# Packed weight loads, a different first group-norm finish, and reordered prologue work in a convolution and scan kernel

A Trainium2 kernel in Tile, reviewed for correctness before it was run.

## The reference

~~~python
import numpy as np
import jax
import jax.numpy as jnp
def _softmax(x, axis=-1):
    return jax.nn.softmax(x, axis=axis)
def _gelu(x):
    return jax.nn.gelu(x, approximate=True)
def _silu(x):
    return jax.nn.silu(x)
def _sigmoid(x):
    return jax.nn.sigmoid(x)
def _layernorm(x, axis=-1, eps=1e-5):
    m = jnp.mean(x, axis=axis, keepdims=True)
    v = jnp.var(x, axis=axis, keepdims=True)
    return (x - m) / jnp.sqrt(v + eps)
def _scatter_add(tgt, idx, src, axis=0):
    return tgt.at[idx].add(src)
def _segment_sum(src, seg, n):
    return jax.ops.segment_sum(src, seg, n)
kernel_name = 'mk_conv_preact_d1_conv_nchw128_efc484'
def setup_inputs(seed: int = 0):
    np.random.seed(seed)
    _w = jnp.asarray
    def _rec_inputs():
        import jax
        import jax.numpy as jnp
        _gk = jax.random.key(seed)
        x = -0.0001732 + 1 * jax.random.normal(jax.random.fold_in(_gk, 1), (4, 128, 96, 96), jnp.float32)
        return x
    x = _rec_inputs()
    def _L0_conv_setup():
        import jax, jax.numpy as jnp
        import numpy as np
        from jax import lax
        B, DIM, H, W = (4, 128, 96, 96)
        HID, MH, G, K = (256, 32, 4, 5)
        DMIN, DMAX = (0.999, 0.9999)
        def _grouped1x1(x, w, b, g):
            Bb, C, L = x.shape
            O = w.shape[0]
            y = jnp.einsum('goc,bgcl->bgol', w.reshape(g, O // g, C // g), x.reshape(Bb, g, C // g, L)).reshape(Bb, O, L)
            return y if b is None else y + b[None, :, None]
        def _conv1x1(x, w, b=None):
            y = jnp.einsum('oc,bcl->bol', w, x)
            return y if b is None else y + b[None, :, None]
        def _scan1d(x, in_proj_w, in_proj_b, dw_w, ssm_in_w, ssm_delta_w, ssm_delta_b, ssm_b_w, ssm_b_b, ssm_c_w, ssm_c_b, ssm_d, ssm_out_w, mix_w, mix_b, out_proj_w, out_proj_b):
            t = _grouped1x1(x, in_proj_w, in_proj_b, G)
            u, gate = (t[:, :HID], t[:, HID:])
            u = jax.nn.silu(u)
            u = lax.conv_general_dilated(u, dw_w, window_strides=(1,), padding=[(K // 2, K // 2)], dimension_numbers=('NCH', 'OIH', 'NCH'), feature_group_count=HID)
            s = _conv1x1(u, ssm_in_w)
            a = DMIN + (DMAX - DMIN) * jax.nn.sigmoid(_conv1x1(u, ssm_delta_w, ssm_delta_b))
            a = jnp.clip(a, 0.0001, 0.9999)
            bb = jnp.tanh(_conv1x1(u, ssm_b_w, ssm_b_b))
            cc = jnp.tanh(_conv1x1(u, ssm_c_w, ssm_c_b))
            prefix = jnp.cumsum(jnp.log(a), axis=-1)
            hst = jnp.exp(prefix) * jnp.cumsum(bb * s * jnp.exp(-prefix), axis=-1)
            u = u + _conv1x1(cc * hst + ssm_d[None, :, None] * s, ssm_out_w)
            u = _grouped1x1(u * jax.nn.sigmoid(gate), mix_w, mix_b, G)
            return _conv1x1(u, out_proj_w, out_proj_b)
        key = jax.random.key(seed)
        ks = jax.random.split(key, 17)
        def rn(k, shape, s=0.05):
            return jax.random.normal(k, shape, dtype=jnp.float32) * s
        return {'x': jax.random.normal(ks[0], (B, DIM, H, W), dtype=jnp.float32), 'in_proj_w': rn(ks[1], (2 * HID, DIM // G)), 'in_proj_b': rn(ks[2], (2 * HID,)), 'dw_w': rn(ks[3], (HID, 1, K)), 'ssm_in_w': rn(ks[4], (MH, HID)), 'ssm_delta_w': rn(ks[5], (MH, HID)), 'ssm_delta_b': rn(ks[6], (MH,)), 'ssm_b_w': rn(ks[7], (MH, HID)), 'ssm_b_b': rn(ks[8], (MH,)), 'ssm_c_w': rn(ks[9], (MH, HID)), 'ssm_c_b': rn(ks[10], (MH,)), 'ssm_d': jnp.ones((MH,), dtype=jnp.float32), 'ssm_out_w': rn(ks[11], (HID, MH)), 'mix_w': rn(ks[12], (HID, HID // G)), 'mix_b': rn(ks[13], (HID,)), 'out_proj_w': rn(ks[14], (DIM, HID)), 'out_proj_b': rn(ks[15], (DIM,)), 'fuse_w': rn(ks[16], (DIM, 4 * DIM)), 'fuse_b': jnp.zeros((DIM,), dtype=jnp.float32)}
    _L0_conv_all = _L0_conv_setup()
    _L0_conv_in = {k: v for k, v in _L0_conv_all.items() if k in ('in_proj_w', 'in_proj_b', 'dw_w', 'ssm_in_w', 'ssm_delta_w', 'ssm_delta_b', 'ssm_b_w', 'ssm_b_b', 'ssm_c_w', 'ssm_c_b', 'ssm_d', 'ssm_out_w', 'mix_w', 'mix_b', 'out_proj_w', 'out_proj_b', 'fuse_w', 'fuse_b', )}
    del _L0_conv_all
    return {
        "x": x,
        "L0_conv_in_proj_w": _L0_conv_in["in_proj_w"],
        "L0_conv_in_proj_b": _L0_conv_in["in_proj_b"],
        "L0_conv_dw_w": _L0_conv_in["dw_w"],
        "L0_conv_ssm_in_w": _L0_conv_in["ssm_in_w"],
        "L0_conv_ssm_delta_w": _L0_conv_in["ssm_delta_w"],
        "L0_conv_ssm_delta_b": _L0_conv_in["ssm_delta_b"],
        "L0_conv_ssm_b_w": _L0_conv_in["ssm_b_w"],
        "L0_conv_ssm_b_b": _L0_conv_in["ssm_b_b"],
        "L0_conv_ssm_c_w": _L0_conv_in["ssm_c_w"],
        "L0_conv_ssm_c_b": _L0_conv_in["ssm_c_b"],
        "L0_conv_ssm_d": _L0_conv_in["ssm_d"],
        "L0_conv_ssm_out_w": _L0_conv_in["ssm_out_w"],
        "L0_conv_mix_w": _L0_conv_in["mix_w"],
        "L0_conv_mix_b": _L0_conv_in["mix_b"],
        "L0_conv_out_proj_w": _L0_conv_in["out_proj_w"],
        "L0_conv_out_proj_b": _L0_conv_in["out_proj_b"],
        "L0_conv_fuse_w": _L0_conv_in["fuse_w"],
        "L0_conv_fuse_b": _L0_conv_in["fuse_b"],
    }
def reference(x, L0_conv_in_proj_w, L0_conv_in_proj_b, L0_conv_dw_w, L0_conv_ssm_in_w, L0_conv_ssm_delta_w, L0_conv_ssm_delta_b, L0_conv_ssm_b_w, L0_conv_ssm_b_b, L0_conv_ssm_c_w, L0_conv_ssm_c_b, L0_conv_ssm_d, L0_conv_ssm_out_w, L0_conv_mix_w, L0_conv_mix_b, L0_conv_out_proj_w, L0_conv_out_proj_b, L0_conv_fuse_w, L0_conv_fuse_b):
    import jax
    import jax.numpy as jnp
    def _L0_conv_ref(x, in_proj_w, in_proj_b, dw_w, ssm_in_w, ssm_delta_w, ssm_delta_b, ssm_b_w, ssm_b_b, ssm_c_w, ssm_c_b, ssm_d, ssm_out_w, mix_w, mix_b, out_proj_w, out_proj_b, fuse_w, fuse_b):
        import jax, jax.numpy as jnp
        import numpy as np
        from jax import lax
        B, DIM, H, W = (4, 128, 96, 96)
        HID, MH, G, K = (256, 32, 4, 5)
        DMIN, DMAX = (0.999, 0.9999)
        def _grouped1x1(x, w, b, g):
            Bb, C, L = x.shape
            O = w.shape[0]
            y = jnp.einsum('goc,bgcl->bgol', w.reshape(g, O // g, C // g), x.reshape(Bb, g, C // g, L)).reshape(Bb, O, L)
            return y if b is None else y + b[None, :, None]
        def _conv1x1(x, w, b=None):
            y = jnp.einsum('oc,bcl->bol', w, x)
            return y if b is None else y + b[None, :, None]
        def _scan1d(x, in_proj_w, in_proj_b, dw_w, ssm_in_w, ssm_delta_w, ssm_delta_b, ssm_b_w, ssm_b_b, ssm_c_w, ssm_c_b, ssm_d, ssm_out_w, mix_w, mix_b, out_proj_w, out_proj_b):
            t = _grouped1x1(x, in_proj_w, in_proj_b, G)
            u, gate = (t[:, :HID], t[:, HID:])
            u = jax.nn.silu(u)
            u = lax.conv_general_dilated(u, dw_w, window_strides=(1,), padding=[(K // 2, K // 2)], dimension_numbers=('NCH', 'OIH', 'NCH'), feature_group_count=HID)
            s = _conv1x1(u, ssm_in_w)
            a = DMIN + (DMAX - DMIN) * jax.nn.sigmoid(_conv1x1(u, ssm_delta_w, ssm_delta_b))
            a = jnp.clip(a, 0.0001, 0.9999)
            bb = jnp.tanh(_conv1x1(u, ssm_b_w, ssm_b_b))
            cc = jnp.tanh(_conv1x1(u, ssm_c_w, ssm_c_b))
            prefix = jnp.cumsum(jnp.log(a), axis=-1)
            hst = jnp.exp(prefix) * jnp.cumsum(bb * s * jnp.exp(-prefix), axis=-1)
            u = u + _conv1x1(cc * hst + ssm_d[None, :, None] * s, ssm_out_w)
            u = _grouped1x1(u * jax.nn.sigmoid(gate), mix_w, mix_b, G)
            return _conv1x1(u, out_proj_w, out_proj_b)
        b_, c, h, w = x.shape
        flat = x.reshape(b_, c, h * w)
        order_v = (np.arange(h)[None, :] * w + np.arange(w)[:, None]).reshape(-1)
        inv_v = np.argsort(order_v)
        seq_h = flat
        seq_v = flat[:, :, order_v]
        seq_all = jnp.concatenate([seq_h, seq_h[:, :, ::-1], seq_v, seq_v[:, :, ::-1]], axis=0)
        y_all = _scan1d(seq_all, in_proj_w, in_proj_b, dw_w, ssm_in_w, ssm_delta_w, ssm_delta_b, ssm_b_w, ssm_b_b, ssm_c_w, ssm_c_b, ssm_d, ssm_out_w, mix_w, mix_b, out_proj_w, out_proj_b)
        y1, y2, y3, y4 = jnp.split(y_all, 4, axis=0)
        h_fwd = y1.reshape(b_, c, h, w)
        h_rev = y2[:, :, ::-1].reshape(b_, c, h, w)
        v_fwd = y3[:, :, inv_v].reshape(b_, c, h, w)
        v_rev = y4[:, :, ::-1][:, :, inv_v].reshape(b_, c, h, w)
        y = jnp.concatenate([h_fwd, h_rev, v_fwd, v_rev], axis=1)
        return jnp.einsum('oc,bchw->bohw', fuse_w, y) + fuse_b[None, :, None, None]
    def _gn(v, G=32, eps=1e-5):
        B_, C_, H_, W_ = v.shape
        g = v.reshape(B_, G, C_ // G, H_, W_)
        m = jnp.mean(g, axis=(2, 3, 4), keepdims=True)
        s = jnp.var(g, axis=(2, 3, 4), keepdims=True)
        return ((g - m) / jnp.sqrt(s + eps)).reshape(v.shape)
    def _ln_c(v, eps=1e-6):
        m = jnp.mean(v, axis=1, keepdims=True)
        s = jnp.var(v, axis=1, keepdims=True)
        return (v - m) / jnp.sqrt(s + eps)
    def _ln_t(v, eps=1e-5):
        m = jnp.mean(v, axis=-1, keepdims=True)
        s = jnp.var(v, axis=-1, keepdims=True)
        return (v - m) / jnp.sqrt(s + eps)
    def _to_tokens(v):
        B_, C_, H_, W_ = v.shape
        return v.reshape(B_, C_, H_ * W_).transpose(0, 2, 1)
    def _from_tokens(t, like):
        B_, C_, H_, W_ = like.shape
        return t.transpose(0, 2, 1).reshape(B_, C_, H_, W_)
    x = x + _L0_conv_ref(_gn(x), L0_conv_in_proj_w, L0_conv_in_proj_b, L0_conv_dw_w, L0_conv_ssm_in_w, L0_conv_ssm_delta_w, L0_conv_ssm_delta_b, L0_conv_ssm_b_w, L0_conv_ssm_b_b, L0_conv_ssm_c_w, L0_conv_ssm_c_b, L0_conv_ssm_d, L0_conv_ssm_out_w, L0_conv_mix_w, L0_conv_mix_b, L0_conv_out_proj_w, L0_conv_out_proj_b, L0_conv_fuse_w, L0_conv_fuse_b)
    return x
~~~

## The kernel before

This version passed the check below.

~~~python
from contextlib import ExitStack
import concourse.bass as bass
import concourse.tile as tile
from concourse import mybir
from concourse._compat import with_exitstack
from concourse.masks import make_identity
F32 = mybir.dt.float32
I32 = mybir.dt.int32
AF = mybir.ActivationFunctionType
ALU = mybir.AluOpType
P = 128
B, DIM, HH, WW = 4, 128, 96, 96
L = HH * WW
HID, MH, K = 256, 32, 5
GN_GROUPS, GN_EPS = 32, 1e-5
DMIN, DMAX = 0.999, 0.9999
PAD = K // 2
R = 4
LN = 16
NS = HH // LN
N = LN * WW // R
M = WW // R
LAG = 6
UB = 8
@with_exitstack
def conv_preact_kernel(
    ctx: ExitStack,
    tc: tile.TileContext,
    xr: bass.AP,
    xs: bass.AP,
    in_wT: bass.AP,
    in_b: bass.AP,
    dw_v: bass.AP,
    dw_c: bass.AP,
    proj_wT: bass.AP,
    proj_b: bass.AP,
    ssm_d: bass.AP,
    ssm_out_wT: bass.AP,
    mix_w: bass.AP,
    mix_b: bass.AP,
    out_w: bass.AP,
    out_b: bass.AP,
    fuse_wT: bass.AP,
    fuse_b: bass.AP,
    out: bass.AP,
):
    nc = tc.nc
    wp = ctx.enter_context(tc.tile_pool(name="weights", bufs=1))
    big = ctx.enter_context(tc.tile_pool(name="big", bufs=1))
    sp = ctx.enter_context(tc.tile_pool(name="stats", bufs=2))
    ps = ctx.enter_context(tc.tile_pool(name="psum", bufs=1, space=bass.MemoryType.PSUM))
    acc = big.tile([P, HH, R, M], F32, name="acc")
    accf = acc.rearrange("p h r m -> p (h r m)")
    x_in = [big.tile([P, R, N + 1], F32, name=f"x_in{s}") for s in range(2)]
    phases = [
        (b, order, dirs)
        for b in range(B)
        for order, dirs in (("V", ((0, 2), (1, 3))), ("H", ((2, 0), (3, 1))))
    ]
    units = []
    for ph, (b, order, dirs) in enumerate(phases):
        for st in range(NS):
            for p in range(R):
                for s in range(2):
                    units.append(
                        {
                            "b": b,
                            "order": order,
                            "lay": dirs[s][0],
                            "dir": dirs[s][1],
                            "st": st,
                            "step": ph * NS + st,
                            "p": p,
                            "s": s,
                            "k": 2 * p + s,
                            "id": f"{ph}_{st}_{p}_{s}",
                        }
                    )
    NU = len(units)
    psum = ps.tile([P, 8, 512], F32, name="psum")
    SSM, TAPS, CONV = 0, 0, (4, 5)
    FRONT = (7, 6, 2, 3)
    GATE = (6, 4, 5, 7)
    W_F, W_R, FREE = 7, 6, 6
    def bank(i):
        return psum[:, i, :]
    def mm(o, col, lhsT, rhs, start, stop):
        r = slice(32 * col, 32 * col + 32)
        nc.tensor.matmul(o[r, : rhs.shape[-1]], lhsT, rhs, start=start, stop=stop,
                         skip_group_check=True)
    gmeans = wp.tile([P, 2, P], F32, name="gmean")
    gmean = gmeans[:, 0, :]
    per = DIM // GN_GROUPS
    nc.gpsimd.memset(gmean, 1.0 / per)
    for base, step, mult in ((0, -per, 1), (per - 1, per, -1)):
        nc.gpsimd.affine_select(
            out=gmean,
            in_=gmean,
            compare_op=ALU.is_ge,
            fill=0.0,
            base=base,
            pattern=[[step, GN_GROUPS], [0, per]],
            channel_multiplier=mult,
        )
    for e in range(2):
        nc.gpsimd.tensor_copy(gmeans[:, 1, bass.ts(e, 64)], gmeans[:, 0, bass.ts(1 - e, 64)])
    gmask = wp.tile([P, 4], F32, name="gmask")
    nc.gpsimd.memset(gmask, 1.0)
    for base, step, mult in ((0, -MH, 1), (MH - 1, MH, -1)):
        nc.gpsimd.affine_select(
            out=gmask,
            in_=gmask,
            compare_op=ALU.is_ge,
            fill=0.0,
            base=base,
            pattern=[[step, 4]],
            channel_multiplier=mult,
        )
    SC = 384
    NSC = L // SC
    stats = {}
    def stats_of(b):
        if b not in stats:
            stats[b] = sp.tile([P, NSC, 6], F32, tag="bn", name=f"bn_{b}")
        return stats[b]
    def stats_finish(b, newton):
        mv = sp.tile([P, 2], F32, tag="mv", name=f"mv_{b}")
        nc.vector.bn_aggr(mv, stats[b].rearrange("p c s -> p (c s)"))
        yield
        pm = bank(FREE)
        nc.tensor.matmul(pm[:, 0:1], gmean, mv[:, 0:1], start=True, stop=True)
        mean = sp.tile([P, 1], F32, tag="mean", name=f"mean_{b}")
        nc.vector.tensor_copy(mean, pm[:, 0:1])
        dev = sp.tile([P, 1], F32, tag="dev", name=f"dev_{b}")
        nc.vector.tensor_sub(dev, mv[:, 0:1], mean)
        ex = sp.tile([P, 1], F32, tag="ex", name=f"ex_{b}")
        nc.vector.scalar_tensor_tensor(ex, dev, dev, mv[:, 1:2], ALU.mult, ALU.add)
        gm4 = sp.tile([P, 4], F32, tag="gm4", name=f"gm4_{b}")
        nc.vector.tensor_scalar_mul(gm4, gmask, mean)
        yield
        pv = bank(FREE)
        for e in range(2):
            nc.tensor.matmul(pv[:, e : e + 1], gmeans[:, e, :], ex, start=True, stop=True)
        var = sp.tile([P, 2], F32, tag="var", name=f"var_{b}")
        nc.vector.tensor_scalar_add(var, pv[:, 0:2], GN_EPS)
        inv = sp.tile([P, 2], F32, tag="inv", name=f"inv_{b}")
        bits = inv.bitcast(I32)
        nc.vector.tensor_single_scalar(bits, var.bitcast(I32), 1, ALU.logical_shift_right)
        nc.vector.tensor_scalar(bits, bits, -1.0, float(0x5F3759DF), ALU.mult, ALU.add)
        err = sp.tile([P, 2], F32, tag="err", name=f"err_{b}")
        for _ in range(3):
            newton.tensor_mul(err, inv, inv)
            newton.tensor_mul(err, err, var)
            newton.tensor_scalar(err, err, -0.5, 1.5, ALU.mult, ALU.add)
            newton.tensor_mul(inv, inv, err)
        yield
        wns = sp.tile([P, 2, P], F32, tag="wn", name=f"wn_{b}")
        for e in range(2):
            nc.vector.tensor_scalar_mul(wns[:, e, :], w_in[:, e, :], inv[:, e : e + 1])
        wn = wns[:, 0, :]
        yield
        pb = bank(FREE)
        nc.tensor.matmul(pb[:, 0:4], wn, gm4, start=True, stop=True)
        for g in range(4):
            for q in range(R):
                mm(pb[:, 4 + g : 5 + g], q, wn[0:32, 32 * g : 32 * g + 32], mean[0:32, :], True, True)
        bn = sp.tile([P, 8], F32, tag="bnorm", name=f"bnorm_{b}")
        nc.vector.tensor_sub(bn, b_in, pb[:, 0:8])
        nc.vector.tensor_scalar_mul(bn[:, 2:4], bn[:, 2:4], 0.5)
        stats[b] = (wns, bn)
    def half(s):
        return slice(64 * s, 64 * s + 64)
    def load_front(step, s, r, q):
        if step * UB < NU:
            un = units[step * UB + s]
            nc.sync.dma_start(
                x_in[s][r, q, :], xs[un["b"], un["lay"], r, q, bass.ds(un["st"] * N, N + 1)]
            )
    def gate_at(un):
        return (un["p"] + PAD) % R, (un["p"] + PAD) // R
    def load_gate(i):
        if i < NU:
            un = units[i]
            q, _ = gate_at(un)
            nc.sync.dma_start(
                x_in[un["s"]][half(1 - un["s"]), q, :],
                xs[un["b"], un["lay"], half(1 - un["s"]), q, bass.ds(un["st"] * N, N + 1)],
            )
    b0 = phases[0][0]
    for c in range(0, NSC, 2):
        nc.sync.dma_start(
            accf[:, bass.ds(c * SC, 2 * SC)], xr[b0, :, bass.ds(c * SC, 2 * SC)]
        )
        for e in (c, c + 1):
            nc.vector.bn_stats(stats_of(b0)[:, e, :], accf[:, bass.ts(e, SC)])
    for s in range(2):
        load_front(0, s, half(s), slice(0, R))
    for i in range(UB):
        load_gate(i)
    def load(src, shape, name, pool=wp):
        t = pool.tile(shape, F32, tag=name, name=name)
        nc.scalar.dma_start(t, src)
        return t
    w_in = load(in_wT, [P, 2, P], "w_in")
    b_in = load(in_b, [P, 8], "b_in")
    w_tap = load(dw_c, [P, K], "w_tap")
    w_proj = load(proj_wT, [P, 2, 4 * MH], "w_proj")
    b_proj = load(proj_b, [P, 2], "b_proj")
    d_sb = load(ssm_d, [P, 1], "d_sb")
    w_so = load(ssm_out_wT, [P, HID], "w_so")
    silu_table = wp.tile([P, 1], F32, name="silu_table")
    nc.gpsimd.memset(silu_table, 0.0)
    nc.scalar.activation(silu_table, silu_table, AF.Silu)
    nc.vector.tensor_scalar_mul(b_proj[64:P, 0:1], b_proj[64:P, 0:1], 0.5)
    nc.vector.tensor_scalar_mul(
        w_proj[:, :, 2 * MH : 3 * MH], w_proj[:, :, 2 * MH : 3 * MH], 0.5
    )
    def less_of(p):
        return 1 if p < 2 else 0
    def less_rows(s, p):
        low = 64 * ((less_of(p) + s + 1) % 2)
        return slice(low, low + 64)
    band = wp.tile([P, 2, R, 4, 32], F32, name="band")
    less = wp.tile([P, R, 4, 32], F32, name="less")
    w_fin = wp.tile([P, 4, 2, P], F32, name="w_fin")
    b_fin = wp.tile([P, 1], F32, name="b_fin")
    with tc.tile_pool(name="prep", bufs=1) as pp:
        w_dw = load(dw_v, [P, 2, 4, 8], "w_dw", pp)
        id32 = pp.tile([P, 32], F32, name="id32")
        ident = pp.tile([P, P], F32, name="ident")
        make_identity(nc, ident)
        for q in range(R):
            r = slice(32 * q, 32 * q + 32)
            nc.gpsimd.tensor_copy(id32[r, :], ident[r, r])
        for s in range(2):
            for p in range(R):
                for k in range(2):
                    r, to = slice(0, P), band[:, s, p]
                    if k == less_of(p):
                        r, to = less_rows(s, p), less[:, p]
                    for g in range(4):
                        m = R * k - p + R - 1
                        nc.gpsimd.tensor_scalar_mul(
                            to[r, g, :], id32[r, :], w_dw[r, s, g, m : m + 1]
                        )
        w_out = load(out_w, [P, HID], "w_out", pp)
        w_fuse = load(fuse_wT, [P, 4, P], "w_fuse", pp)
        b_mix = load(mix_b, [P, 2], "b_mix", pp)
        b_out = load(out_b, [P, 1], "b_out", pp)
        b_fuse = load(fuse_b, [P, 1], "b_fuse", pp)
        w_mix = load(mix_w, [P, 2, P], "w_mix", pp)
        w_of = pp.tile([P, 4, 2, P], F32, name="w_of")
        for d in range(4):
            for j in range(2):
                pt = bank(2 * (d % 4) + j)
                nc.tensor.matmul(
                    pt[:, :P], w_out[:, bass.ts(j, P)], w_fuse[:, d, :], start=True, stop=True
                )
                nc.scalar.copy(w_of[:, d, j, :], pt[:, :P])
        for d in range(4):
            for j in range(2):
                pt = bank(2 * (d % 4) + j)
                nc.tensor.matmul(
                    pt[:, :P], w_mix[:, j, :], w_of[:, d, j, :], start=True, stop=True
                )
                nc.scalar.mul(w_fin[:, d, j, :], pt[:, :P], 0.5)
        pb = bank(0)
        terms = [(w_of[:, d, j, :], b_mix[:, j : j + 1]) for d in range(4) for j in range(2)]
        terms += [(w_fuse[:, d, :], b_out) for d in range(4)]
        for i, (lhsT, rhs) in enumerate(terms):
            nc.tensor.matmul(
                pb[:, 0:1], lhsT, rhs, start=(i == 0), stop=(i == len(terms) - 1)
            )
        nc.scalar.activation(b_fin, pb[:, 0:1], AF.Identity, bias=b_fuse)
    wk = ctx.enter_context(tc.tile_pool(name="work", bufs=2))
    def stats_chunk(b, c):
        t = wk.tile([P, SC], F32, tag="xs", name=f"xs_{b}_{c}")
        nc.sync.dma_start(t, xr[b, :, bass.ts(c, SC)])
        nc.vector.bn_stats(stats_of(b)[:, c, :], t)
    sils = {}
    def front(i, banks):
        step, g = divmod(i, R)
        if step * UB >= NU:
            return
        un = units[step * UB]
        wn, bn = stats[un["b"]]
        if g == 0:
            sils[step] = wk.tile([P, 2, 2, 4, N + 1], F32, tag="sil", name=f"sil_{step}")
        sil = sils[step]
        for s in range(2):
            for j in range(2):
                r = slice(64 * s + 32 * j, 64 * s + 32 * j + 32)
                for c in range(4):
                    m, q = (c, g) if j else (g, (c + 2 * s) % R)
                    mm(bank(banks[2 * s + j]), c, wn[r, s, 32 * m : 32 * m + 32],
                       x_in[s][r, q, :], True, True)
        for s in range(2):
            for j in range(2):
                nc.scalar.activation(
                    sil[:, s, j, g, :],
                    bank(banks[2 * s + j])[:, : N + 1],
                    AF.Silu,
                    bias=bn[:, 1:2] if j else bn[:, 4 + g : 5 + g],
                )
            if g == R - 1:
                for j in range(2):
                    ends = slice(64 * s, 64 * s + 64), slice(64 - 64 * s, P - 64 * s)
                    if un["st"] == 0:
                        r, q = (slice(0, P), slice(0, 2)) if j else (ends[0], slice(0, 4))
                        nc.gpsimd.memset(sil[r, s, j, q, 0:1], 0.0)
                    if un["st"] == NS - 1:
                        r, q = (slice(0, P), slice(2, 4)) if j else (ends[1], slice(0, 4))
                        nc.gpsimd.memset(sil[r, s, j, q, N : N + 1], 0.0)
        for s in range(2):
            load_front(step + 1, s, slice(64 * s + 32, 64 * s + 64), slice(g, g + 1))
        if g == R - 1:
            for s in range(2):
                load_front(step + 1, s, slice(64 * s, 64 * s + 32), slice(0, R))
    def gate(bi, s, j, to):
        un = units[bi]
        q, off = gate_at(un)
        r = slice(64 * (1 - s) + 32 * j, 64 * (1 - s) + 32 * j + 32)
        nc.tensor.matmul(bank(to)[:, :N], stats[un["b"]][0][r, s, :], x_in[s][r, q, off : off + N],
                         start=True, stop=True)
    def out_of(bi, s, j):
        z, p = scans[units[bi]["step"]][1], units[bi]["p"]
        r = slice(64 * j + 32 * s, 64 * j + 32 * s + 32)
        nc.tensor.matmul(bank(SSM + 2 * s + j)[:, :N], w_so[r, bass.ts(j, P)], z[r, p, :],
                         start=True, stop=True)
    def sigmoids(bi, banks):
        bn = stats[units[bi]["b"]][1]
        for s, bu in enumerate(units[bi : bi + 2]):
            gv = wk.tile([P, 2, N], F32, tag="gv", bufs=4, name=f"gv_{bu['id']}")
            for j in range(2):
                nc.scalar.activation(
                    gv[:, j, :],
                    bank(banks[2 * s + j])[:, :N],
                    AF.Tanh,
                    bias=bn[:, 2 + j : 3 + j],
                    scale=0.5,
                )
            load_gate(bi + s + UB)
            bu["v"] = gv
    def gates_and_out(bi):
        gate(bi, 0, 0, GATE[0])
        gate(bi, 0, 1, GATE[1])
        gate(bi, 1, 0, GATE[2])
        out_of(bi, 1, 0)
        out_of(bi, 0, 0)
        out_of(bi, 0, 1)
        out_of(bi, 1, 1)
        gate(bi, 1, 1, GATE[3])
        sigmoids(bi, GATE)
    def gating(bi, s):
        v = units[bi + s]["v"]
        pz = psum[:, SSM + 2 * s : SSM + 2 * s + 2, :N]
        nc.vector.tensor_add(pz, pz, us[bi][:, s])
        nc.vector.scalar_tensor_tensor(v, v, 1.0, pz, ALU.add, ALU.mult)
    us = {}
    def conv(i, banks):
        un = units[i]
        sil, p = sils[un["step"]], un["p"]
        k = less_of(p)
        for s in range(2):
            for g in range(4):
                mm(bank(banks[s]), g, band[:, s, p, g, :], sil[:, s, 0, g, 1 - k : 1 - k + N],
                   True, False)
        for g in range(4):
            for s in range(2):
                r = less_rows(s, p)
                mm(bank(banks[s]), g, less[r, p, g, :], sil[r, s, 0, g, k : k + N], False, True)
        for s in range(2):
            nc.scalar.copy(us[i][:, s, 0, :], bank(banks[s])[:, :N])
    def new_u(i):
        us[i] = wk.tile([P, 2, 2, N], F32, tag="u", bufs=LAG + 1, name=f"u_{units[i]['id']}")
    def taps(i, ks):
        un = units[i]
        sil = sils[un["step"]][:, :, 1]
        part = psum[:, TAPS : TAPS + 2, :N]
        for k in ks:
            off, q = divmod(un["p"] + k, R)
            src = sil[:, :, q, off : off + N]
            if k == 0:
                nc.scalar.activation(part, src, AF.Copy, scale=w_tap[:, 0:1])
            else:
                nc.vector.scalar_tensor_tensor(
                    us[i][:, :, 1, :] if k == K - 1 else part,
                    src,
                    w_tap[:, k : k + 1],
                    part,
                    ALU.mult,
                    ALU.add,
                )
    scans = {}
    qb, qc, qa, qs = (slice(MH * i, MH * (i + 1)) for i in range(4))
    def proj(i, banks):
        step, p = units[i]["step"], units[i]["p"]
        if step not in scans:
            scans[step] = [
                wk.tile([P, N, R], F32, tag="t0", name=f"t0_{step}").rearrange("p n r -> p r n"),
                wk.tile([P, R, N], F32, tag="t1", bufs=3, name=f"t1_{step}"),
            ]
        ta, tb = scans[step]
        for j in range(2):
            for bk, cols in zip(banks, ((qb, qb, qa, qa), (qs, qs, qc, qc))):
                for c in range(4):
                    mm(bank(bk), c, w_proj[:, j, cols[c]], us[i][:, c % 2, j, :], j == 0, j == 1)
        pa, pb = (bank(bk)[:, :N] for bk in banks)
        tm = wk.tile([P, N], F32, tag="tm", name=f"tm_{units[i]['id']}")
        nc.scalar.activation(tm, pa, AF.Tanh, bias=b_proj[:, 0:1])
        nc.scalar.copy(tb[0:64, p, :], pb[0:64, :])
        nc.scalar.activation(tb[64:P, p, :], pb[64:P, :], AF.Tanh, bias=b_proj[64:P, 1:2])
        a = ta[64:P, p, :]
        half = (DMAX - DMIN) / 2
        nc.gpsimd.tensor_scalar(a, tm[64:P, :], half, DMIN + half, ALU.mult, ALU.add)
        nc.gpsimd.tensor_scalar(a, a, 0.9999, 0.0001, ALU.min, ALU.max)
        nc.gpsimd.tensor_mul(ta[0:64, p, :], tb[0:64, p, :], tm[0:64, :])
    def scale_s(i):
        s = scans[units[i]["step"]][1][0:64, units[i]["p"], :]
        nc.scalar.activation(s, s, AF.Copy, scale=d_sb[0:64, 0:1])
    def first_tap(i):
        if i < NU:
            new_u(i)
            taps(i, range(1))
    def scan(step, part):
        ta = scans[step][0]
        seq = ta.rearrange("p r n -> p (n r)")
        r = bass.ts(part, R * N // 2)
        if part:
            init = ta[64:P, R - 1, N // 2 - 1 : N // 2]
        elif units[step * UB]["st"] == 0:
            init = 0.0
        else:
            init = scans[step - 1][0][64:P, R - 1, N - 1 : N]
        nc.vector.tensor_tensor_scan(
            seq[64:P, r], seq[64:P, r], seq[0:64, r], init, ALU.mult, ALU.add
        )
    def outputs(step, p):
        ta, tb = scans[step]
        nc.gpsimd.tensor_mul(ta[0:64, p, :], tb[64:P, p, :], ta[64:P, p, :])
        nc.gpsimd.tensor_add(tb[0:64, p, :], ta[0:64, p, :], tb[0:64, p, :])
        nc.gpsimd.tensor_copy(tb[64:P, p, :], tb[0:64, p, :])
    reload = []
    def accumulate(bu, bk, adder=nc.gpsimd, last=False):
        b, s, p, st = bu["b"], bu["s"], bu["p"], bu["st"]
        py = bank(bk)
        for j in range(2):
            for c in range(4):
                mm(py, c, w_fin[:, bu["dir"], j, 32 * c : 32 * c + 32], bu["v"][:, j, :],
                   j == 0, j == 1)
        y = py[:, :N]
        if not (last and s == 1):
            ys = wk.tile([P, N], F32, tag="ys", name=f"ys_{bu['id']}")
            if s == 0 and bu["order"] == "H":
                nc.scalar.activation(ys, y, AF.Identity, bias=b_fin)
            else:
                nc.scalar.copy(ys, y)
            y = ys
        if s == 1:
            y, p, st = y[:, ::-1], R - 1 - p, NS - 1 - st
        if bu["order"] == "V":
            part = acc.rearrange("p (m q) r c -> p m q r c", q=R)[
                :, :, p, :, bass.ds(st * LN // R, LN // R)
            ]
            y = y.rearrange("p (c r m) -> p m r c", r=R, m=M)
        else:
            part = acc[:, bass.ts(st, LN), p, :]
            y = y.rearrange("p (h m) -> p h m", m=M)
        def add():
            adder.tensor_add(part, y, part)
            if bu["order"] == "H" and bu["st"] >= NS // 2 and bu["p"] == R - 1:
                halves = [bass.ts(2 * st + e, LN * WW // 2) for e in range(2)]
                for r in halves:
                    nc.sync.dma_start(out[b, :, r], accf[:, r])
                if b + 1 < B:
                    reload.extend((b + 1, r) for r in halves)
        return add
    later = []
    waiting = []
    def recurrence(t):
        i, k = 2 * t, t % R
        if k < 2 and 0 <= t // R - 1 < NU // UB:
            scan(t // R - 1, k)
        if 0 <= i - 10 < NU:
            outputs(units[i - 10]["step"], units[i - 10]["p"])
    def pair(t):
        i, k, bi = 2 * t, t % R, 2 * (t - LAG)
        back = bi >= 0
        late = bi > 2 and (bi - 2) % (NU // B) == 0
        front(t + R, FRONT)
        if len(reload) == 4:
            for b, r in reload:
                nc.sync.dma_start(accf[:, r], xr[b, :, r])
            reload.clear()
        taps(i, range(1, K))
        conv(i, CONV)
        if not back:
            first_tap(i + 2)
        recurrence(t)
        un = units[i]
        if un["order"] == "V" and un["b"] + 1 < B and k > 1:
            for e in range(2):
                stats_chunk(un["b"] + 1, un["st"] * R + 2 * (k - 2) + e)
        if later and k > 1:
            next(later[0], None)
        if un["order"] == "V" and un["b"] + 1 < B and un["st"] == NS - 1 and k == R - 1:
            later[:] = [stats_finish(un["b"] + 1, nc.gpsimd)]
        if waiting and not late:
            accumulate(waiting.pop(0), W_F)()
        if back:
            gates_and_out(bi)
            for s in range(2):
                gating(bi, s)
            if waiting:
                add = accumulate(waiting.pop(0), W_R)
                if not late:
                    add()
            first_tap(i + 2)
        if t > 0:
            scale_s(i - 2)
        proj(i, CONV)
        if late:
            add()
            accumulate(waiting.pop(0), W_F)()
        if back:
            waiting.extend(units[bi : bi + 2])
    def tail():
        first, banks = NU // 2 - LAG, (6, 7, 4, 5)
        def gates(n):
            for s in range(2):
                for j in range(2):
                    gate(2 * n, s, j, banks[2 * s + j])
            sigmoids(2 * n, banks)
        def outs(n):
            if n < NU // 2:
                outputs(units[2 * n]["step"], units[2 * n]["p"])
        gates(first)
        scale_s(NU - 2)
        outs(first + 1)
        for n in range(first, NU // 2):
            for s in range(2):
                for j in range(2):
                    out_of(2 * n, s, j)
            for s in range(2):
                gating(2 * n, s)
            for s, adder in ((0, nc.gpsimd), (1, nc.vector)):
                accumulate(waiting.pop(0), banks[2 + s], adder)()
            if n == first:
                for part in range(2):
                    scan(NU // UB - 1, part)
            outs(n + 2)
            if n + 1 < NU // 2:
                gates(n + 1)
            waiting.extend(units[2 * n : 2 * n + 2])
        for s in range(2):
            accumulate(waiting.pop(0), banks[2 + s], nc.vector, True)()
    for _ in stats_finish(b0, nc.vector):
        pass
    for i in range(R):
        front(i, [4 * (i % 2) + e for e in range(4)])
    new_u(0)
    taps(0, range(1))
    with tc.manual_schedule(
        engines={nc.tensor.engine, nc.vector.engine, nc.scalar.engine, nc.gpsimd.engine}
    ):
        for t in range(NU // 2):
            pair(t)
        tail()
_NAMES = [
    "xr", "xs", "in_wT", "in_b", "dw_v", "dw_c", "proj_wT", "proj_b", "ssm_d", "ssm_out_wT",
    "mix_w", "mix_b", "out_w", "out_b", "fuse_wT", "fuse_b",
]
def kernel(**inputs):
    import numpy as np
    import concourse.bacc as bacc
    from concourse.bass_utils import run_bass_kernel_spmd
    v = {k.removeprefix("L0_conv_"): np.asarray(a) for k, a in inputs.items()}
    x = v["x"]
    def halves(wT):
        return wT.reshape(2, P, -1).transpose(1, 0, 2)
    seq_h = x.reshape(B, DIM, L)
    seq_v = x.transpose(0, 1, 3, 2).reshape(B, DIM, L)
    seqs = np.stack([seq_v, seq_v[:, :, ::-1], seq_h, seq_h[:, :, ::-1]], axis=1)
    seqs[:, 1::2] = np.roll(seqs[:, 1::2], 64, axis=2)
    seqs = np.pad(seqs, ((0, 0), (0, 0), (0, 0), (PAD, PAD)))
    dw = np.pad(v["dw_w"].reshape(HID, K)[:P].reshape(4, 32, K), ((0, 0), (0, 0), (R - 1, R)))
    bb, cb, db = v["ssm_b_b"], v["ssm_c_b"], v["ssm_delta_b"]
    mix = np.zeros((P, 2, P), np.float32)
    for g in range(4):
        r = slice((g % 2) * 64, (g % 2) * 64 + 64)
        mix[r, g // 2, r] = v["mix_w"][g * 64 : (g + 1) * 64, :]
    w_in = v["in_proj_w"].reshape(4, P, 32).transpose(0, 2, 1).reshape(P, P)
    laid = {
        "xr": x.reshape(B, DIM, HH, M, R).transpose(0, 1, 2, 4, 3).reshape(B, DIM, L),
        "xs": seqs.reshape(B, 4, DIM, L // R + 1, R).transpose(0, 1, 2, 4, 3),
        "in_wT": np.stack([w_in, np.roll(w_in, 64, axis=0)], axis=1),
        "in_b": np.concatenate(
            [v["in_proj_b"].reshape(4, P).T, np.tile(v["in_proj_b"][:P].reshape(4, 32).T, (R, 1))],
            axis=1,
        ),
        "dw_v": np.stack([dw[..., q : q + 8] for q in range(R)])
        .transpose(0, 2, 1, 3)[[[0, 2], [1, 3], [2, 0], [3, 1]]]
        .transpose(0, 2, 1, 3, 4)
        .reshape(P, 2, 4, 8),
        "dw_c": v["dw_w"].reshape(HID, K)[P:],
        "proj_wT": halves(
            np.concatenate(
                [v["ssm_b_w"], v["ssm_c_w"], v["ssm_delta_w"], v["ssm_in_w"]], axis=0
            ).T
        ),
        "proj_b": np.stack(
            [np.concatenate([bb, bb, db, db]), np.concatenate([cb, cb, cb, cb])], axis=1
        ),
        "ssm_d": np.tile(v["ssm_d"], 4).reshape(P, 1),
        "ssm_out_wT": np.tile(v["ssm_out_w"].T, (4, 1)),
        "mix_w": mix,
        "mix_b": v["mix_b"].reshape(2, P).T,
        "out_w": v["out_proj_w"],
        "out_b": v["out_proj_b"].reshape(P, 1),
        "fuse_wT": v["fuse_w"].reshape(DIM, 4, DIM).transpose(2, 1, 0),
        "fuse_b": v["fuse_b"].reshape(P, 1),
    }
    nc = bacc.Bacc("TRN2", target_bir_lowering=False, num_devices=1)
    arrays, args = {}, []
    for name in _NAMES:
        a = np.ascontiguousarray(laid[name])
        arrays[f"in_{name}"] = a
        args.append(
            nc.dram_tensor(
                f"in_{name}", a.shape, mybir.dt.from_np(a.dtype), kind="ExternalInput"
            ).ap()
        )
    res = nc.dram_tensor("out_0", (B, DIM, L), F32, kind="ExternalOutput").ap()
    with tile.TileContext(nc) as tc:
        conv_preact_kernel(tc, *args, res)
    r = run_bass_kernel_spmd(nc, [arrays], core_ids=[0])
    y = r.results[0]["out_0"].reshape(B, DIM, HH, R, M)
    return np.ascontiguousarray(y.transpose(0, 1, 2, 4, 3)).reshape(B, DIM, HH, WW)
~~~

## The change

The change shortens the time before the main loop. Fourteen small weight tensors are packed on the host into `small`, `fuse` and `main`, so three DMAs replace fourteen and interleave with larger input chunks. The first image's inverse deviation comes from a ScalarE `Sqrt` and a VectorE `reciprocal`, while later images keep the Newton iteration on GpSimd. In the first six trips `front` is issued after `conv`, so the first convolution does not queue behind the next step's projection.

~~~diff
--- before.py
+++ after.py
@@ -27,22 +27,11 @@
     ctx: ExitStack,
     tc: tile.TileContext,
     xr: bass.AP,
     xs: bass.AP,
-    in_wT: bass.AP,
-    in_b: bass.AP,
-    dw_v: bass.AP,
-    dw_c: bass.AP,
-    proj_wT: bass.AP,
-    proj_b: bass.AP,
-    ssm_d: bass.AP,
-    ssm_out_wT: bass.AP,
-    mix_w: bass.AP,
-    mix_b: bass.AP,
-    out_w: bass.AP,
-    out_b: bass.AP,
-    fuse_wT: bass.AP,
-    fuse_b: bass.AP,
+    small: bass.AP,
+    fuse: bass.AP,
+    main: bass.AP,
     out: bass.AP,
 ):
     nc = tc.nc
     wp = ctx.enter_context(tc.tile_pool(name="weights", bufs=1))
@@ -122,9 +111,9 @@
     def stats_of(b):
         if b not in stats:
             stats[b] = sp.tile([P, NSC, 6], F32, tag="bn", name=f"bn_{b}")
         return stats[b]
-    def stats_finish(b, newton):
+    def stats_finish(b):
         mv = sp.tile([P, 2], F32, tag="mv", name=f"mv_{b}")
         nc.vector.bn_aggr(mv, stats[b].rearrange("p c s -> p (c s)"))
         yield
         pm = bank(FREE)
@@ -143,17 +132,21 @@
             nc.tensor.matmul(pv[:, e : e + 1], gmeans[:, e, :], ex, start=True, stop=True)
         var = sp.tile([P, 2], F32, tag="var", name=f"var_{b}")
         nc.vector.tensor_scalar_add(var, pv[:, 0:2], GN_EPS)
         inv = sp.tile([P, 2], F32, tag="inv", name=f"inv_{b}")
-        bits = inv.bitcast(I32)
-        nc.vector.tensor_single_scalar(bits, var.bitcast(I32), 1, ALU.logical_shift_right)
-        nc.vector.tensor_scalar(bits, bits, -1.0, float(0x5F3759DF), ALU.mult, ALU.add)
-        err = sp.tile([P, 2], F32, tag="err", name=f"err_{b}")
-        for _ in range(3):
-            newton.tensor_mul(err, inv, inv)
-            newton.tensor_mul(err, err, var)
-            newton.tensor_scalar(err, err, -0.5, 1.5, ALU.mult, ALU.add)
-            newton.tensor_mul(inv, inv, err)
+        if b == b0:
+            nc.scalar.activation(inv, var, AF.Sqrt)
+            nc.vector.reciprocal(inv, inv)
+        else:
+            bits = inv.bitcast(I32)
+            nc.vector.tensor_single_scalar(bits, var.bitcast(I32), 1, ALU.logical_shift_right)
+            nc.vector.tensor_scalar(bits, bits, -1.0, float(0x5F3759DF), ALU.mult, ALU.add)
+            err = sp.tile([P, 2], F32, tag="err", name=f"err_{b}")
+            for _ in range(3):
+                nc.gpsimd.tensor_mul(err, inv, inv)
+                nc.gpsimd.tensor_mul(err, err, var)
+                nc.gpsimd.tensor_scalar(err, err, -0.5, 1.5, ALU.mult, ALU.add)
+                nc.gpsimd.tensor_mul(inv, inv, err)
         yield
         wns = sp.tile([P, 2, P], F32, tag="wn", name=f"wn_{b}")
         for e in range(2):
             nc.vector.tensor_scalar_mul(wns[:, e, :], w_in[:, e, :], inv[:, e : e + 1])
@@ -185,33 +178,44 @@
             nc.sync.dma_start(
                 x_in[un["s"]][half(1 - un["s"]), q, :],
                 xs[un["b"], un["lay"], half(1 - un["s"]), q, bass.ds(un["st"] * N, N + 1)],
             )
+    def load(src, name, pool=wp):
+        t = pool.tile(list(src.shape), F32, tag=name, name=name)
+        nc.scalar.dma_start(t, src)
+        return t
+    def load_x(chunks):
+        for c, n in chunks:
+            nc.sync.dma_start(accf[:, bass.ds(c * SC, n * SC)], xr[b0, :, bass.ds(c * SC, n * SC)])
+            for e in range(c, c + n):
+                nc.vector.bn_stats(stats_of(b0)[:, e, :], accf[:, bass.ts(e, SC)])
     b0 = phases[0][0]
-    for c in range(0, NSC, 2):
-        nc.sync.dma_start(
-            accf[:, bass.ds(c * SC, 2 * SC)], xr[b0, :, bass.ds(c * SC, 2 * SC)]
-        )
-        for e in (c, c + 1):
-            nc.vector.bn_stats(stats_of(b0)[:, e, :], accf[:, bass.ts(e, SC)])
+    first_table = wp.tile([P, 1], F32, name="first_table")
+    nc.gpsimd.memset(first_table, 1.0)
+    nc.scalar.activation(first_table, first_table, AF.Sqrt)
+    prep = tc.tile_pool(name="prep", bufs=1)
+    pp = prep.__enter__()
+    load_x([(0, 4)])
+    w_small = load(small, "small")
+    load_x([(4, 4)])
+    w_out_fuse = load(fuse, "fuse", pp)
+    load_x([(8, 4)])
+    w_main = load(main, "main")
+    load_x([(12, 4), (16, 4), (20, 2), (22, 2)])
     for s in range(2):
         load_front(0, s, half(s), slice(0, R))
     for i in range(UB):
         load_gate(i)
-    def load(src, shape, name, pool=wp):
-        t = pool.tile(shape, F32, tag=name, name=name)
-        nc.scalar.dma_start(t, src)
-        return t
-    w_in = load(in_wT, [P, 2, P], "w_in")
-    b_in = load(in_b, [P, 8], "b_in")
-    w_tap = load(dw_c, [P, K], "w_tap")
-    w_proj = load(proj_wT, [P, 2, 4 * MH], "w_proj")
-    b_proj = load(proj_b, [P, 2], "b_proj")
-    d_sb = load(ssm_d, [P, 1], "d_sb")
-    w_so = load(ssm_out_wT, [P, HID], "w_so")
-    silu_table = wp.tile([P, 1], F32, name="silu_table")
-    nc.gpsimd.memset(silu_table, 0.0)
-    nc.scalar.activation(silu_table, silu_table, AF.Silu)
+    w_dw = w_small[:, 0:64].rearrange("p (s g m) -> p s g m", s=2, g=4)
+    b_in, w_tap, b_proj = w_small[:, 64:72], w_small[:, 72:77], w_small[:, 77:79]
+    d_sb, b_mix, b_out, b_fuse = (w_small[:, a:b] for a, b in ((79, 80), (80, 82), (82, 83), (83, 84)))
+    w_out = w_out_fuse[:, 0:HID]
+    w_fuse = w_out_fuse[:, HID : HID + 4 * P].rearrange("p (d c) -> p d c", d=4)
+    w_mix = w_out_fuse[:, HID + 4 * P :].rearrange("p (j c) -> p j c", j=2)
+    w_in, w_proj = (
+        w_main[:, bass.ts(e, HID)].rearrange("p (j c) -> p j c", j=2) for e in range(2)
+    )
+    w_so = w_main[:, bass.ts(2, HID)]
     nc.vector.tensor_scalar_mul(b_proj[64:P, 0:1], b_proj[64:P, 0:1], 0.5)
     nc.vector.tensor_scalar_mul(
         w_proj[:, :, 2 * MH : 3 * MH], w_proj[:, :, 2 * MH : 3 * MH], 0.5
     )
@@ -223,56 +227,49 @@
     band = wp.tile([P, 2, R, 4, 32], F32, name="band")
     less = wp.tile([P, R, 4, 32], F32, name="less")
     w_fin = wp.tile([P, 4, 2, P], F32, name="w_fin")
     b_fin = wp.tile([P, 1], F32, name="b_fin")
-    with tc.tile_pool(name="prep", bufs=1) as pp:
-        w_dw = load(dw_v, [P, 2, 4, 8], "w_dw", pp)
-        id32 = pp.tile([P, 32], F32, name="id32")
-        ident = pp.tile([P, P], F32, name="ident")
-        make_identity(nc, ident)
-        for q in range(R):
-            r = slice(32 * q, 32 * q + 32)
-            nc.gpsimd.tensor_copy(id32[r, :], ident[r, r])
-        for s in range(2):
-            for p in range(R):
-                for k in range(2):
-                    r, to = slice(0, P), band[:, s, p]
-                    if k == less_of(p):
-                        r, to = less_rows(s, p), less[:, p]
-                    for g in range(4):
-                        m = R * k - p + R - 1
-                        nc.gpsimd.tensor_scalar_mul(
-                            to[r, g, :], id32[r, :], w_dw[r, s, g, m : m + 1]
-                        )
-        w_out = load(out_w, [P, HID], "w_out", pp)
-        w_fuse = load(fuse_wT, [P, 4, P], "w_fuse", pp)
-        b_mix = load(mix_b, [P, 2], "b_mix", pp)
-        b_out = load(out_b, [P, 1], "b_out", pp)
-        b_fuse = load(fuse_b, [P, 1], "b_fuse", pp)
-        w_mix = load(mix_w, [P, 2, P], "w_mix", pp)
-        w_of = pp.tile([P, 4, 2, P], F32, name="w_of")
-        for d in range(4):
-            for j in range(2):
-                pt = bank(2 * (d % 4) + j)
-                nc.tensor.matmul(
-                    pt[:, :P], w_out[:, bass.ts(j, P)], w_fuse[:, d, :], start=True, stop=True
-                )
-                nc.scalar.copy(w_of[:, d, j, :], pt[:, :P])
-        for d in range(4):
-            for j in range(2):
-                pt = bank(2 * (d % 4) + j)
-                nc.tensor.matmul(
-                    pt[:, :P], w_mix[:, j, :], w_of[:, d, j, :], start=True, stop=True
-                )
-                nc.scalar.mul(w_fin[:, d, j, :], pt[:, :P], 0.5)
-        pb = bank(0)
-        terms = [(w_of[:, d, j, :], b_mix[:, j : j + 1]) for d in range(4) for j in range(2)]
-        terms += [(w_fuse[:, d, :], b_out) for d in range(4)]
-        for i, (lhsT, rhs) in enumerate(terms):
+    id32 = pp.tile([P, 32], F32, name="id32")
+    ident = pp.tile([P, P], F32, name="ident")
+    make_identity(nc, ident)
+    for q in range(R):
+        r = slice(32 * q, 32 * q + 32)
+        nc.gpsimd.tensor_copy(id32[r, :], ident[r, r])
+    for s in range(2):
+        for p in range(R):
+            for k in range(2):
+                r, to = slice(0, P), band[:, s, p]
+                if k == less_of(p):
+                    r, to = less_rows(s, p), less[:, p]
+                for g in range(4):
+                    m = R * k - p + R - 1
+                    nc.gpsimd.tensor_scalar_mul(
+                        to[r, g, :], id32[r, :], w_dw[r, s, g, m : m + 1]
+                    )
+    w_of = pp.tile([P, 4, 2, P], F32, name="w_of")
+    for d in range(4):
+        for j in range(2):
+            pt = bank(2 * (d % 4) + j)
             nc.tensor.matmul(
-                pb[:, 0:1], lhsT, rhs, start=(i == 0), stop=(i == len(terms) - 1)
+                pt[:, :P], w_out[:, bass.ts(j, P)], w_fuse[:, d, :], start=True, stop=True
             )
-        nc.scalar.activation(b_fin, pb[:, 0:1], AF.Identity, bias=b_fuse)
+            nc.scalar.copy(w_of[:, d, j, :], pt[:, :P])
+    for d in range(4):
+        for j in range(2):
+            pt = bank(2 * (d % 4) + j)
+            nc.tensor.matmul(
+                pt[:, :P], w_mix[:, j, :], w_of[:, d, j, :], start=True, stop=True
+            )
+            nc.scalar.mul(w_fin[:, d, j, :], pt[:, :P], 0.5)
+    pb = bank(0)
+    terms = [(w_of[:, d, j, :], b_mix[:, j : j + 1]) for d in range(4) for j in range(2)]
+    terms += [(w_fuse[:, d, :], b_out) for d in range(4)]
+    for i, (lhsT, rhs) in enumerate(terms):
+        nc.tensor.matmul(
+            pb[:, 0:1], lhsT, rhs, start=(i == 0), stop=(i == len(terms) - 1)
+        )
+    nc.scalar.activation(b_fin, pb[:, 0:1], AF.Identity, bias=b_fuse)
+    prep.__exit__(None, None, None)
     wk = ctx.enter_context(tc.tile_pool(name="work", bufs=2))
     def stats_chunk(b, c):
         t = wk.tile([P, SC], F32, tag="xs", name=f"xs_{b}_{c}")
         nc.sync.dma_start(t, xr[b, :, bass.ts(c, SC)])
@@ -486,16 +483,18 @@
     def pair(t):
         i, k, bi = 2 * t, t % R, 2 * (t - LAG)
         back = bi >= 0
         late = bi > 2 and (bi - 2) % (NU // B) == 0
-        front(t + R, FRONT)
+        if back:
+            front(t + R, FRONT)
         if len(reload) == 4:
             for b, r in reload:
                 nc.sync.dma_start(accf[:, r], xr[b, :, r])
             reload.clear()
         taps(i, range(1, K))
         conv(i, CONV)
         if not back:
+            front(t + R, FRONT)
             first_tap(i + 2)
         recurrence(t)
         un = units[i]
         if un["order"] == "V" and un["b"] + 1 < B and k > 1:
@@ -503,9 +502,9 @@
                 stats_chunk(un["b"] + 1, un["st"] * R + 2 * (k - 2) + e)
         if later and k > 1:
             next(later[0], None)
         if un["order"] == "V" and un["b"] + 1 < B and un["st"] == NS - 1 and k == R - 1:
-            later[:] = [stats_finish(un["b"] + 1, nc.gpsimd)]
+            later[:] = [stats_finish(un["b"] + 1)]
         if waiting and not late:
             accumulate(waiting.pop(0), W_F)()
         if back:
             gates_and_out(bi)
@@ -553,10 +552,11 @@
                 gates(n + 1)
             waiting.extend(units[2 * n : 2 * n + 2])
         for s in range(2):
             accumulate(waiting.pop(0), banks[2 + s], nc.vector, True)()
-    for _ in stats_finish(b0, nc.vector):
+    for _ in stats_finish(b0):
         pass
+    nc.scalar.activation(first_table, first_table, AF.Silu)
     for i in range(R):
         front(i, [4 * (i % 2) + e for e in range(4)])
     new_u(0)
     taps(0, range(1))
@@ -565,12 +565,9 @@
     ):
         for t in range(NU // 2):
             pair(t)
         tail()
-_NAMES = [
-    "xr", "xs", "in_wT", "in_b", "dw_v", "dw_c", "proj_wT", "proj_b", "ssm_d", "ssm_out_wT",
-    "mix_w", "mix_b", "out_w", "out_b", "fuse_wT", "fuse_b",
-]
+_NAMES = ["xr", "xs", "small", "fuse", "main"]
 def kernel(**inputs):
     import numpy as np
     import concourse.bacc as bacc
     from concourse.bass_utils import run_bass_kernel_spmd
@@ -589,38 +586,39 @@
     for g in range(4):
         r = slice((g % 2) * 64, (g % 2) * 64 + 64)
         mix[r, g // 2, r] = v["mix_w"][g * 64 : (g + 1) * 64, :]
     w_in = v["in_proj_w"].reshape(4, P, 32).transpose(0, 2, 1).reshape(P, P)
-    laid = {
-        "xr": x.reshape(B, DIM, HH, M, R).transpose(0, 1, 2, 4, 3).reshape(B, DIM, L),
-        "xs": seqs.reshape(B, 4, DIM, L // R + 1, R).transpose(0, 1, 2, 4, 3),
-        "in_wT": np.stack([w_in, np.roll(w_in, 64, axis=0)], axis=1),
-        "in_b": np.concatenate(
-            [v["in_proj_b"].reshape(4, P).T, np.tile(v["in_proj_b"][:P].reshape(4, 32).T, (R, 1))],
-            axis=1,
-        ),
-        "dw_v": np.stack([dw[..., q : q + 8] for q in range(R)])
+    small = [
+        np.stack([dw[..., q : q + 8] for q in range(R)])
         .transpose(0, 2, 1, 3)[[[0, 2], [1, 3], [2, 0], [3, 1]]]
-        .transpose(0, 2, 1, 3, 4)
-        .reshape(P, 2, 4, 8),
-        "dw_c": v["dw_w"].reshape(HID, K)[P:],
-        "proj_wT": halves(
+        .transpose(0, 2, 1, 3, 4),
+        v["in_proj_b"].reshape(4, P).T,
+        np.tile(v["in_proj_b"][:P].reshape(4, 32).T, (R, 1)),
+        v["dw_w"].reshape(HID, K)[P:],
+        np.concatenate([bb, bb, db, db]),
+        np.concatenate([cb, cb, cb, cb]),
+        np.tile(v["ssm_d"], 4),
+        v["mix_b"].reshape(2, P).T,
+        v["out_proj_b"],
+        v["fuse_b"],
+    ]
+    fuse = [v["out_proj_w"], v["fuse_w"].reshape(DIM, 4, DIM).transpose(2, 1, 0), mix]
+    main = [
+        w_in,
+        np.roll(w_in, 64, axis=0),
+        halves(
             np.concatenate(
                 [v["ssm_b_w"], v["ssm_c_w"], v["ssm_delta_w"], v["ssm_in_w"]], axis=0
             ).T
         ),
-        "proj_b": np.stack(
-            [np.concatenate([bb, bb, db, db]), np.concatenate([cb, cb, cb, cb])], axis=1
-        ),
-        "ssm_d": np.tile(v["ssm_d"], 4).reshape(P, 1),
-        "ssm_out_wT": np.tile(v["ssm_out_w"].T, (4, 1)),
-        "mix_w": mix,
-        "mix_b": v["mix_b"].reshape(2, P).T,
-        "out_w": v["out_proj_w"],
-        "out_b": v["out_proj_b"].reshape(P, 1),
-        "fuse_wT": v["fuse_w"].reshape(DIM, 4, DIM).transpose(2, 1, 0),
-        "fuse_b": v["fuse_b"].reshape(P, 1),
+        np.tile(v["ssm_out_w"].T, (4, 1)),
+    ]
+    laid = {
+        "xr": x.reshape(B, DIM, HH, M, R).transpose(0, 1, 2, 4, 3).reshape(B, DIM, L),
+        "xs": seqs.reshape(B, 4, DIM, L // R + 1, R).transpose(0, 1, 2, 4, 3),
     }
+    for name, parts in (("small", small), ("fuse", fuse), ("main", main)):
+        laid[name] = np.concatenate([a.reshape(P, -1) for a in parts], axis=1)
     nc = bacc.Bacc("TRN2", target_bir_lowering=False, num_devices=1)
     arrays, args = {}, []
     for name in _NAMES:
         a = np.ascontiguousarray(laid[name])
~~~

## The check

The check is the build for the chip, then a run in the instruction-level simulator with its race detector on. The run must end, and the outputs must be finite and agree with the reference within bounds. The ways it can end:

A. it passes
B. a data race: two accesses to the same memory (SBUF, PSUM or DRAM) that nothing orders, a PSUM bank conflict among them
C. a semaphore race: a wait that different increments can meet, or an increment or clear that is not ordered with a wait and can change what the wait sees
D. deadlock or hang: instructions wait on each other for ever, whether the build finds the cycle, the simulator stops, or the run times out
E. NaN or inf turns up in an output or on the way
F. wrong values: finite, but they differ from the reference by more than the check allows
G. a read of memory that was never written or still holds another tile's data, or an access out of bounds
H. the build refuses the kernel: no space, an operand or instruction that the hardware rules do not allow, or a check of the builder such as low-precision accumulation
I. the chip stops the program with an error

## The review, before the run

**SBUF space.** This is the place with the least slack.
- Counting per partition with slots rounded to 32 bytes, `wk` needs 3072 (xs) + 49280 (sil) + 12288 (gv) + 43008 (u, seven buffers) + 12288 (t0) + 18432 (t1) + 3072 (tm) + 3072 (ys) = 144512.
- `big` needs 49216 and `sp` needs 3776.
- `wp` was 14560. It is now 14784: the packed `small` takes 352 where four 32-byte slots stood.
- The sum is 212288 against 224 KiB less 16 KiB, which is 212992. About 700 bytes remain, less any reserved constants.
- `prep` (about 8.8 KB) is closed before `wk` opens, so the two need not coexist.
- `wp` tiles are now created while `prep` is open. The old code already took `wp` tiles with later pools open, and the closing order is still last in, first out. An allocator that placed tiles singly could leave a hole here; with space reserved per pool there is none.

**Packed layouts.**
- `small` is 64 + 4 + 4 + 5 + 1 + 1 + 1 + 2 + 1 + 1 = 84 columns. The slices 0:64, 64:72, 72:77, 77:79, 79:80, 80:82, 82:83 and 83:84 match in order.
- The depthwise block is (4, 32, 2, 4, 8) before `reshape(P, -1)`, which agrees with `"p (s g m) -> p s g m"`.
- `fuse` is 256 + 512 + 256 columns, and `w_mix` starts at 768.
- `main` is 128 + 128 + 256 + 256 columns. `bass.ts(e, HID)` picks the pair of input weights and then the projection; `bass.ts(2, HID)` picks `w_so`.
- Scaling `b_proj[64:P, 0:1]` and the delta columns of `w_proj` touches only their own columns.

**Lifetimes.** `w_out`, `w_fuse`, `w_mix`, `id32`, `ident` and `w_of` are last read before `prep.__exit__`. `b_mix`, `b_out`, `b_fuse` and `w_dw` now live in `wp`. Nothing from `prep` is read later.

**Input statistics.** The `load_x` chunks cover 0–3, 4–7, 8–11, 12–15, 16–19, 20–21 and 22–23. All 24 records are written once, so `bn_aggr` reads no unwritten record.

**First inverse deviation.** `var` carries `GN_EPS` and is near 1, so the square root and reciprocal are finite and well inside tolerance. `first_table` is set to 1.0 before its first `Sqrt`, and its later `Silu` result feeds nothing. The Trainium skill, "ScalarE: Activation LUTs", says a table load is placed before each activation that needs one, so moving between sets costs time only. `b0` is bound before the generator first runs.

**Moved `front`, t = 0 to 5.**
- `taps` and `conv` at trip t read `sils[t // 4]`, which was filled at least one trip earlier.
- `first_tap(i + 2)` still follows `front`. At t = 3 it reads `sil_1`, whose last quarter `front(7)` writes just before it.
- `sil` has two slots. `sil_2` is first written at t = 4 and needs `sil_0`, whose last readers are `taps(6)` and `conv(6)` at t = 3. The wait points backward in program order, so there is no cycle.
- PSUM: `front` uses 7, 6, 2 and 3, `conv` and `proj` use 4 and 5, and taps use 0 and 1. `gates_and_out` and `accumulate` do not run before t = 6, and from t = 6 the old order holds.

**`x_in` reload.** `load_front` still follows the matmuls that read its rows, and each `load_gate` still targets the opposite half. Moving `front` does not change which data a trip sees.

**Ordering in general.** There are no hand-written semaphores. Every new access goes through tiles, and within the manual region each dependency points to earlier code.

**Operand forms.** Weights are now views of a tile. Slices, `rearrange`, `[P, 1]` scalars and matmul operands of such views stay fp32 aligned, with dim 0 stepping one row.

The least-trusted place is the SBUF total together with the interleaved pool lifetimes. The count still fits.

Chances: A 0.88, B 0.02, C 0.01, D 0.02, E 0.01, F 0.02, G 0.01, H 0.03, I 0.00.

Forecast: A

## The result

The version passed the check. It also gave the right result on a Trainium2 chip.

## Why

No run with a part left out is shown, so what follows is read from the code and agrees with the pass in the check and on the chip. The slips named below were not run.

**SBUF.** With slots rounded to 32 bytes, the pools that live through the loop take 144512 (`wk`) + 49216 (`big`) + 3776 (`sp`) + 14784 (`wp`) = 212288 bytes per partition. The Trainium skill, "SBUF — State Buffer", puts the usable space at about 208 KiB, so a few hundred bytes remain. `prep` holds about 8.8 KB more, and `prep.__exit__(None, None, None)` stands before `wk = ctx.enter_context(...)`. Leaving `prep` open would give 221120 bytes, which does not fit by this count. The pass settles that the pools fit; it does not show the builder's own limit or how it placed the `wp` tiles made while `prep` was open.

**Packed weights.** The host concatenates each list after `reshape(P, -1)`, and the kernel cuts at the same offsets. `small` has 84 columns and the last slice is `(83, 84)`. `fuse` has 256 + 512 + 256, matching `w_out_fuse[:, HID + 4 * P :]` for `w_mix`. `main` has 128 + 128 + 256 + 256. Two parts of `small` in exchanged order, or a slice one column off but still inside the tensor, would have put wrong weights into the arithmetic: every column is written, so no uninitialised read would show it.

**Statistics.** The chunks in `load_x` cover records 0 to 23 once each. Without `(22, 2)`, `bn_aggr` would have read two records that were never written. Each `bn_stats` reads the `accf` columns that the DMA just above it loads, and the tile dependencies order the two.

**First inverse deviation.** `nc.scalar.activation(inv, var, AF.Sqrt)` is followed by `nc.vector.reciprocal(inv, inv)`. `var` already holds `GN_EPS`, so it is positive, and the input is drawn with unit variance, so it is near 1. The code does not use the engine's own reciprocal square root. How much of the tolerance is spent is not printed.

**Moved `front`.** While `back` is false, `conv(i, CONV)` now precedes `front(t + R, FRONT)`.
- At trip 4, `taps(8, ...)` and `conv(8, ...)` read `sil_1`. Its four quarters come from `front(4)` to `front(7)` at trips 0 to 3, all earlier in code.
- `sil_2` first appears in `front(8)` at trip 4 and takes the slot of `sil_0`. The last readers of `sil_0` are `taps(6)` and `conv(6)` at trip 3. The waiter, `front(8)`, stands after the holders, so no circular wait forms.
- In PSUM, `front` uses banks 7, 6, 2 and 3, `conv` and `proj` use 4 and 5, and the taps use 0 and 1. The open accumulation in `conv` (`True, False`, then `False, True`) is therefore untouched by `front`.
- `gates_and_out`, which uses the banks of both, starts at trip 6, when `back` is true and the old order returns.

Had the call been moved under `if back:` without the second call under `if not back:`, `front(4)` to `front(9)` would never be issued. `first_tap(8)` at trip 3 would then look up `sils[1]`, which would not exist, and tracing would stop.

**Not settled.** No timing is shown, so whether the prologue became shorter is open. Where the builder put the table loads is not shown either.

## On a chip

The chip's `Sqrt` is table-driven: the Trainium skill, "ScalarE: Activation LUTs", reports at most 58 ULP measured in [1,2) under a much looser generation budget. The reported chip run gave the right result on that run's input; the margin is not shown.

## The review in hindsight

The forecast was right. What decided it was working out the two places with real numbers: the SBUF sum of 212288 against about 208 KiB, and the `sil` reuse, "The wait points backward in program order, so there is no cycle". The column offsets of the packed tensors were also matched part by part, which is a direct way to see that kind of slip by reading.

One argument is weaker than it looks. "At t = 3 it reads `sil_1`, whose last quarter `front(7)` writes just before it" is true of the order, but that quarter is not the one this read depends on. `first_tap(8)` has `p` = 0 and k = 0, so `divmod(un["p"] + k, R)` gives quarter 0, which `front(4)` wrote at trip 0. The quarter written by `front(7)` is first needed by `taps(8, range(1, K))` at trip 4. The conclusion is unaffected.

## What to carry to other kernels

When small inputs are packed into one tensor, add up the column widths in host order and match every kernel slice to them; a mismatch that stays inside the packed tensor reads written memory, so a check for uninitialised reads will not catch it. When a producer call is moved within a software-pipelined loop, list which trip writes each part of the buffer, which trip first reads that part, and which trip last reads the slot it reuses. When tiles move between pools, sum the bytes of the pools open at the same time, rounding included.
